# A change to a kernel

A Trainium2 kernel in Tile. Each change is traced through the code before it is run; then its result is given, and at the end why.

## The inputs

From the reference program:

~~~python
kernel_name = 'mk_decoder_preln_d1_seqx_r4_e43b97'
~~~

The reference program's inputs, by name, type and shape:

~~~text
x: float32 [16, 112, 512]
ctx_2048: float32 [16, 375, 512]
mask_BxS2_ik0: int32 [16, 375]
L0_attn_Wq: float32 [512, 512]
L0_attn_Wk: float32 [512, 512]
L0_attn_Wv: float32 [512, 512]
L0_attn_Wo: float32 [512, 512]
L0_attn_Wdown: float32 [32, 32]
L0_attn_Wup: float32 [32, 32]
L0_xattn_Wq: float32 [512, 512]
L0_xattn_bq: float32 [512]
L0_xattn_Wk: float32 [512, 512]
L0_xattn_bk: float32 [512]
L0_xattn_Wv: float32 [512, 512]
L0_xattn_bv: float32 [512]
L0_xattn_Wo: float32 [512, 512]
L0_xattn_bo: float32 [512]
L0_xattn_ln_gamma: float32 [512]
L0_xattn_ln_beta: float32 [512]
L0_xattn_residual_scale: float32 []
L0_ffn_W1: float32 [2048, 512]
L0_ffn_W2: float32 [512, 2048]
L0_ffn_W3: float32 [2048, 512]
~~~

## The kernel

This version passes the check below.

~~~python
import math
from contextlib import ExitStack
import concourse.bass as bass
import concourse.tile as tile
from concourse import mybir
from concourse.bass import ds, ts
from concourse.masks import make_identity
from concourse._compat import with_exitstack
F32 = mybir.dt.float32
I32 = mybir.dt.int32
U8 = mybir.dt.uint8
AF = mybir.ActivationFunctionType
ALU = mybir.AluOpType
AX = mybir.AxisListType
P = 128
B, S, D = 16, 112, 512
S2 = 375
NT = B * S
TT = NT // P
C = D // P
H, DH = 16, 32
HG = 4
KC = 3
KP = S2 // KC
FF = 2048
FC = FF // P
GB = 4
GT = GB * S
NG = B // GB
EPS = 1e-5
LIM = 1e4
SCALE = 1.0 / math.sqrt(DH)
CLIP = 50.0 * math.sqrt(DH)
FB = 2 * P
@with_exitstack
def decoder_layer(
    ctx: ExitStack,
    tc: tile.TileContext,
    x: bass.AP,
    ctx_t: bass.AP,
    mask_t: bass.AP,
    a_wq: bass.AP,
    a_wk: bass.AP,
    a_wv: bass.AP,
    a_wo_t: bass.AP,
    a_down: bass.AP,
    a_up_t: bass.AP,
    c_wq_t: bass.AP,
    c_bq: bass.AP,
    c_wk_t: bass.AP,
    c_bk: bass.AP,
    c_wv_t: bass.AP,
    c_bv: bass.AP,
    c_wo_t: bass.AP,
    c_bo: bass.AP,
    c_gamma: bass.AP,
    c_beta: bass.AP,
    c_rs: bass.AP,
    f_w1_t: bass.AP,
    f_w2_t: bass.AP,
    f_w3_t: bass.AP,
    out: bass.AP,
):
    nc = tc.nc
    keep = ctx.enter_context(tc.tile_pool(name="keep", bufs=1))
    ps = ctx.enter_context(tc.tile_pool(name="ps", bufs=2, space=bass.MemoryType.PSUM))
    def psum(tag, bufs, shape):
        return ps.tile(shape, F32, tag=tag, bufs=bufs, name=tag)
    ident = keep.tile([P, P], F32, name="ident")
    make_identity(nc, ident)
    eps_t = keep.tile([P, 1], F32, name="eps_t")
    nc.gpsimd.memset(eps_t, EPS)
    ones = keep.tile([P, DH], F32, name="ones")
    nc.gpsimd.memset(ones, 1.0)
    xr = keep.tile([P, TT, D], F32, name="xr")
    xyT = keep.tile([P, C, NT], F32, name="xyT")
    for t in range(TT):
        nc.sync.dma_start(out=xr[:, t, :], in_=x[ts(t, P), :])
    both = ExitStack()
    lnp = both.enter_context(tc.tile_pool(name="lnp", bufs=2))
    def ln_stats(src, mv, k):
        st = lnp.tile([P, 6], F32, tag="st", name="st")
        nc.vector.bn_stats(st, src)
        nc.vector.bn_aggr(mv[:, k, :], st)
    def ln_rstd(mv, n):
        rstd = lnp.tile([P, TT], F32, tag="rstd", name="rstd")
        nc.scalar.activation(rstd[:, :n], mv[:, :n, 1], AF.Sqrt, bias=eps_t)
        nc.vector.reciprocal(rstd[:, :n], rstd[:, :n])
        return rstd
    def normalise(dst, src, mv, rstd, k):
        nc.vector.tensor_scalar(
            dst, src, mv[:, k, 0:1], rstd[:, k : k + 1], op0=ALU.subtract, op1=ALU.mult
        )
    def nan_clean(dst, src, fin):
        nc.gpsimd.tensor_scalar(dst, src, LIM, -LIM, op0=ALU.min, op1=ALU.max)
        nc.vector.tensor_scalar(fin, src, 0.0, 0.0, op0=ALU.mult, op1=ALU.is_equal)
        nc.vector.scalar_tensor_tensor(
            dst, in0=src, scalar=0.0, in1=dst, op0=ALU.max, op1=ALU.min
        )
        nc.vector.copy_predicated(dst, fin, src)
    def nan_clean_bounded(dst, src):
        nc.gpsimd.tensor_scalar(dst, src, LIM, -LIM, op0=ALU.min, op1=ALU.max)
        nc.vector.scalar_tensor_tensor(
            dst, in0=src, scalar=0.0, in1=dst, op0=ALU.max, op1=ALU.min
        )
    def to_features(src, t):
        tr = psum("mm", 2, [P, C, P])
        for c in range(C):
            nc.tensor.transpose(tr[:, c, :], src[:, ts(c, P)], ident)
        nc.scalar.copy(xyT[:, :, ts(t, P)], tr)
    def project_tokens(w, t):
        acc = psum("mm", 2, [P, D])
        for c in range(C):
            nc.tensor.matmul(
                acc, xyT[:, c, ts(t, P)], w[:, c, :], start=(c == 0), stop=(c == C - 1)
            )
        return acc
    def score_pair(rows):
        t = psum("sc", 2, [P, 2, 512])
        return t, t[:rows, :, : HG * S].rearrange("p i (j s) -> p i j s", j=HG)
    def weighted_values(y, sums, v, es, first, last):
        n = v.shape[0]
        for j in range(C):
            for i in range(HG):
                nc.tensor.matmul(
                    y[ts(i, DH), j, :],
                    v[:, HG * j + i, :],
                    es(i)[:, j, :],
                    start=first and j == 0,
                    stop=last,
                    skip_group_check=True,
                )
        for i in range(HG):
            nc.tensor.matmul(
                sums[ts(i, DH), :, :], ones[:n, :], es(i), start=first, stop=last
            )
    def store_features(y, sums, b, scale):
        r = lnp.tile([P, C, S], F32, tag="r", name="r", bufs=1)
        nc.vector.reciprocal(r, sums)
        nc.vector.scalar_tensor_tensor(
            xyT[:, :, ts(b, S)], in0=y, scalar=scale, in1=r, op0=ALU.mult, op1=ALU.mult
        )
    def whole_tiles(g):
        return range((g * GT) // P, ((g + 1) * GT) // P)
    xw = both.enter_context(tc.tile_pool(name="xw", bufs=1))
    w_xq = xw.tile([P, C, D], F32, name="w_xq")
    w_xk = xw.tile([P, C, D], F32, name="w_xk")
    w_xv = xw.tile([P, C, D], F32, name="w_xv")
    w_xo = xw.tile([P, C, D], F32, name="w_xo")
    with ExitStack() as scope:
        sw = scope.enter_context(tc.tile_pool(name="sw", bufs=1))
        wq = sw.tile([P, C, D], F32, name="wq")
        wk = sw.tile([P, C, D], F32, name="wk")
        wv = sw.tile([P, C, D], F32, name="wv")
        wo = sw.tile([P, C, D], F32, name="wo")
        bd_down = sw.tile([P, P], F32, name="bd_down")
        bd_up = sw.tile([P, P], F32, name="bd_up")
        nc.gpsimd.memset(bd_down, 0.0)
        nc.gpsimd.memset(bd_up, 0.0)
        for i in range(HG):
            nc.scalar.dma_start(out=bd_down[ts(i, DH), ts(i, DH)], in_=a_down)
            nc.scalar.dma_start(out=bd_up[ts(i, DH), ts(i, DH)], in_=a_up_t)
        with tc.tile_pool(name="raw", bufs=2) as raw:
            for src, dst in ((a_wq, wq), (a_wk, wk), (a_wv, wv), (a_wo_t, wo)):
                w = raw.tile([P, C, D], F32, tag="w", name="w")
                nc.scalar.dma_start(out=w, in_=src.rearrange("(c p) n -> p c n", p=P))
                for m in range(C):
                    acc = psum("mm", 2, [P, D])
                    if dst is wo:
                        nc.tensor.matmul(acc, bd_up, w[:, m, :], start=True, stop=True)
                    else:
                        for j in range(C):
                            nc.tensor.matmul(
                                acc[:, ts(j, P)],
                                w[:, j, ts(m, P)],
                                bd_down,
                                start=True,
                                stop=True,
                            )
                    nc.scalar.copy(dst[:, m, :], acc)
        for w, src in ((w_xk, c_wk_t), (w_xv, c_wv_t), (w_xq, c_wq_t), (w_xo, c_wo_t)):
            nc.sync.dma_start(out=w, in_=src.rearrange("(c p) n -> p c n", p=P))
        qk = scope.enter_context(tc.tile_pool(name="qk", bufs=2))
        att = scope.enter_context(tc.tile_pool(name="att", bufs=4))
        mv1 = lnp.tile([P, TT, 2], F32, tag="mv", name="mv1")
        for t in range(TT):
            ln_stats(xr[:, t, :], mv1, t)
        rstd1 = ln_rstd(mv1, TT)
        for t in range(TT):
            xn = lnp.tile([P, D], F32, tag="xn", name="xn")
            normalise(xn, xr[:, t, :], mv1, rstd1, t)
            to_features(xn, t)
        for g in range(NG):
            qT = qk.tile([P, C, GT], F32, tag="qT", name="qT")
            kT = qk.tile([P, C, GT], F32, tag="kT", name="kT")
            for w, dst in ((wq, qT), (wk, kT)):
                for j in range(C):
                    acc = psum("mm", 2, [P, D])
                    for c in range(C):
                        nc.tensor.matmul(
                            acc[:, :GT],
                            w[:, c, ts(j, P)],
                            xyT[:, c, ts(g, GT)],
                            start=(c == 0),
                            stop=(c == C - 1),
                        )
                    nc.scalar.copy(dst[:, j, :], acc[:, :GT])
            vs = []
            for bl in range(GB):
                b = g * GB + bl
                acc = psum("mm", 2, [P, D])
                for c in range(C):
                    nc.tensor.matmul(
                        acc[:S, :],
                        xyT[:, c, ts(b, S)],
                        wv[:, c, :],
                        start=(c == 0),
                        stop=(c == C - 1),
                    )
                v = att.tile([S, H, DH], F32, tag="v", name="v", bufs=5)
                nc.scalar.copy(v.rearrange("p h r -> p (h r)"), acc[:S, :])
                vs.append(v)
            for bl in range(GB):
                b = g * GB + bl
                scs = [score_pair(S) for _ in range(2)]
                for j in range(C):
                    for i in range(HG):
                        r = ds(i * DH, DH)
                        nc.tensor.matmul(
                            scs[i // 2][1][:, i % 2, j, :],
                            qT[r, j, ts(bl, S)],
                            kT[r, j, ts(bl, S)],
                            start=True,
                            stop=True,
                        )
                eTs = []
                for _, sc in scs:
                    mx = att.tile([S, 2, HG], F32, tag="mx", name="mx")
                    nc.vector.tensor_reduce(mx, sc, AX.X, ALU.max)
                    e = att.tile([S, 2, HG, S], F32, tag="e", name="e", bufs=3)
                    nc.vector.tensor_tensor(
                        e, sc, mx.unsqueeze(3).to_broadcast([S, 2, HG, S]), ALU.subtract
                    )
                    nc.scalar.activation(e, e, AF.Exp, scale=SCALE)
                    for i in range(2):
                        tr = psum("mm", 2, [P, C, P])
                        for j in range(C):
                            nc.tensor.transpose(tr[:S, j, :S], e[:, i, j, :], ident[:S, :S])
                        eT = att.tile([S, HG, S], F32, tag="eT", name="eT", bufs=8)
                        nc.scalar.copy(eT, tr[:S, :, :S])
                        eTs.append(eT)
                y = psum("ys", 2, [P, C, S])
                sums = psum("ys", 2, [P, C, S])
                weighted_values(y, sums, vs[bl], lambda i: eTs[i], True, True)
                store_features(y, sums, b, 1.0)
            tiles = whole_tiles(g)
            mv = lnp.tile([P, TT, 2], F32, tag="mv", name="mv2")
            for k, t in enumerate(tiles):
                acc = project_tokens(wo, t)
                nc.vector.tensor_tensor(xr[:, t, :], acc, xr[:, t, :], ALU.add)
                ln_stats(xr[:, t, :], mv, k)
            rstd = ln_rstd(mv, len(tiles))
            for k, t in enumerate(tiles):
                xn = lnp.tile([P, D], F32, tag="xn", name="xn")
                normalise(xn, xr[:, t, :], mv, rstd, k)
                hs = lnp.tile([P, D], F32, tag="hs", name="hs")
                nan_clean_bounded(hs, xn)
                to_features(hs, t)
    with ExitStack() as scope:
        xc = scope.enter_context(tc.tile_pool(name="xc", bufs=1))
        xp = scope.enter_context(tc.tile_pool(name="xp", bufs=2))
        bq = xc.tile([P, C], F32, name="bq")
        bk = xc.tile([P, C], F32, name="bk")
        nc.scalar.dma_start(out=bq, in_=c_bq)
        nc.scalar.dma_start(out=bk, in_=c_bk)
        rows = {}
        for name, src in (("bv", c_bv), ("bo", c_bo), ("gamma", c_gamma), ("beta", c_beta)):
            rows[name] = xc.tile([P, D], F32, name=name)
            nc.scalar.dma_start(out=rows[name], in_=src.partition_broadcast(P))
        rs = xc.tile([P, 1], F32, name="rs")
        nc.scalar.dma_start(out=rs, in_=c_rs.partition_broadcast(P))
        nc.vector.tensor_scalar(rs, rs, 0.0, 0.3, op0=ALU.max, op1=ALU.min)
        mi = xc.tile([KP, B * KC], I32, name="mi")
        nc.scalar.dma_start(out=mi, in_=mask_t)
        hi = xc.tile([KP, B * KC], F32, name="hi")
        nc.vector.tensor_scalar(hi, mi, 0.5, 2.0 * CLIP, op0=ALU.is_gt, op1=ALU.mult)
        nc.vector.tensor_scalar(hi, hi, -CLIP, None, op0=ALU.add)
        zero = xc.tile([KP, B * KC], F32, name="zero")
        nc.vector.tensor_scalar(zero, hi, 0.0, None, op0=ALU.min)
        def queries(g):
            qT = xp.tile([P, C, GT], F32, tag="qT", name="qT")
            for j in range(C):
                acc = psum("mm", 2, [P, D])
                for c in range(C):
                    nc.tensor.matmul(
                        acc[:, :GT],
                        w_xq[:, c, ts(j, P)],
                        xyT[:, c, ts(g, GT)],
                        start=(c == 0),
                        stop=(c == C - 1),
                    )
                raw = xp.tile([P, GT], F32, tag="qraw", name="raw")
                nc.scalar.activation(raw, acc[:, :GT], AF.Identity, bias=bq[:, j : j + 1])
                fin = xp.tile([P, GT], U8, tag="qfin", name="fin")
                nan_clean(qT[:, j, :], raw, fin)
            return qT
        def keys_values(b):
            craw = xp.tile([P, C, S2], F32, tag="craw", name="craw", bufs=1)
            nc.sync.dma_start(out=craw, in_=ctx_t[b])
            cT = xp.tile([P, C, S2], F32, tag="cT", name="cT")
            for half in range(2):
                fin = xp.tile([P, 2, S2], U8, tag="cfin", name="fin")
                nan_clean(cT[:, ts(half, 2), :], craw[:, ts(half, 2), :], fin)
            kT = xp.tile([P, C, S2], F32, tag="kT", name="kT")
            for half in range(2):
                raw = xp.tile([P, 2, S2], F32, tag="kraw", name="raw")
                for jj in range(2):
                    j = 2 * half + jj
                    acc = psum("mm", 2, [P, D])
                    for c in range(C):
                        nc.tensor.matmul(
                            acc[:, :S2],
                            w_xk[:, c, ts(j, P)],
                            cT[:, c, :],
                            start=(c == 0),
                            stop=(c == C - 1),
                        )
                    nc.scalar.activation(
                        raw[:, jj, :], acc[:, :S2], AF.Identity, bias=bk[:, j : j + 1]
                    )
                fin = xp.tile([P, 2, S2], U8, tag="cfin", name="fin")
                nan_clean(kT[:, ts(half, 2), :], raw, fin)
            v = xp.tile([KP, KC, H, DH], F32, tag="v", name="v")
            for kc in range(KC):
                acc = psum("mm", 2, [P, D])
                for c in range(C):
                    nc.tensor.matmul(
                        acc[:KP, :],
                        cT[:, c, ts(kc, KP)],
                        w_xv[:, c, :],
                        start=(c == 0),
                        stop=(c == C - 1),
                    )
                raw = xp.tile([KP, H, DH], F32, tag="vraw", name="raw")
                nc.vector.tensor_tensor(
                    raw.rearrange("p h r -> p (h r)"), acc[:KP, :], rows["bv"][:KP, :], ALU.add
                )
                fin = xp.tile([KP, H, DH], U8, tag="vfin", name="fin")
                nan_clean(v[:, kc, :, :], raw, fin)
            return kT, v
        def attend(b, qT, kT, v):
            bl = b % GB
            y = psum("ys", 2, [P, C, S])
            sums = psum("ys", 2, [P, C, S])
            for kc in range(KC):
                scs = [score_pair(KP) for _ in range(2)]
                for j in range(C):
                    for i in range(HG):
                        r = ds(i * DH, DH)
                        nc.tensor.matmul(
                            scs[i // 2][1][:, i % 2, j, :],
                            kT[r, j, ts(kc, KP)],
                            qT[r, j, ts(bl, S)],
                            start=True,
                            stop=True,
                        )
                k = b * KC + kc
                es = []
                for _, sc in scs:
                    e = xp.tile([KP, 2, HG, S], F32, tag="e", name="e", bufs=5)
                    nc.vector.tensor_scalar(
                        e, sc, -CLIP, hi[:, k : k + 1], op0=ALU.max, op1=ALU.min
                    )
                    nc.vector.scalar_tensor_tensor(
                        e, in0=sc, scalar=zero[:, k : k + 1], in1=e, op0=ALU.min, op1=ALU.max
                    )
                    nc.scalar.activation(e, e, AF.Exp, scale=SCALE)
                    es.append(e)
                weighted_values(
                    y, sums, v[:, kc, :, :], lambda i: es[i // 2][:, i % 2], kc == 0, kc == KC - 1
                )
            store_features(y, sums, b, 1.0 / (1.0 + 1e-8))
        ahead = keys_values(0)
        for g in range(NG):
            qT = queries(g)
            for b in range(g * GB, (g + 1) * GB):
                kT, v = ahead
                if b + 1 < B:
                    ahead = keys_values(b + 1)
                attend(b, qT, kT, v)
            tiles = whole_tiles(g)
            mvd = lnp.tile([P, TT, 2], F32, tag="mv", name="mvd")
            deltas = []
            for k, t in enumerate(tiles):
                acc = project_tokens(w_xo, t)
                raw = lnp.tile([P, D], F32, tag="xn", name="raw")
                nc.vector.tensor_tensor(raw, acc, rows["bo"], ALU.add)
                d = xp.tile([P, D], F32, tag="d", name="d", bufs=4)
                fin = lnp.tile([P, D], U8, tag="fin", name="fin")
                nan_clean(d, raw, fin)
                nc.vector.tensor_scalar(d, d, rs, None, op0=ALU.mult)
                ln_stats(d, mvd, k)
                deltas.append(d)
            rstd = ln_rstd(mvd, len(tiles))
            mv = lnp.tile([P, TT, 2], F32, tag="mv", name="mv3")
            for k, t in enumerate(tiles):
                d = deltas[k]
                normalise(d, d, mvd, rstd, k)
                nc.gpsimd.tensor_tensor(d, d, rows["gamma"], ALU.mult)
                nc.gpsimd.tensor_tensor(d, d, rows["beta"], ALU.add)
                nc.vector.tensor_tensor(xr[:, t, :], d, xr[:, t, :], ALU.add)
                ln_stats(xr[:, t, :], mv, k)
            rstd = ln_rstd(mv, len(tiles))
            for k, t in enumerate(tiles):
                xn = lnp.tile([P, D], F32, tag="hs", name="xn")
                normalise(xn, xr[:, t, :], mv, rstd, k)
                to_features(xn, t)
    both.close()
    fw = ctx.enter_context(tc.tile_pool(name="fw", bufs=1))
    w1 = fw.tile([P, C, FF], F32, name="w1")
    w3 = fw.tile([P, C, FF], F32, name="w3")
    w2 = fw.tile([P, FC, D], F32, name="w2")
    for q in range(4):
        for w, src in ((w1, f_w1_t), (w3, f_w3_t)):
            nc.sync.dma_start(
                out=w[:, :, ts(q, FF // 4)],
                in_=src[:, ts(q, FF // 4)].rearrange("(c p) f -> p c f", p=P),
            )
    hp = ctx.enter_context(tc.tile_pool(name="hp", bufs=2))
    with tc.tile_pool(name="had", bufs=2) as had:
        h_a = had.tile([P, P], F32, tag="h", name="h_a")
        nc.vector.tensor_copy(h_a, ident)
        n = 1
        while n < P:
            h_b = had.tile([P, P], F32, tag="h", name="h_b")
            a = h_a.rearrange("p (m two n) -> p m two n", two=2, n=n)
            o = h_b.rearrange("p (m two n) -> p m two n", two=2, n=n)
            nc.vector.tensor_tensor(o[:, :, 0, :], a[:, :, 0, :], a[:, :, 1, :], ALU.add)
            nc.vector.tensor_tensor(o[:, :, 1, :], a[:, :, 0, :], a[:, :, 1, :], ALU.subtract)
            h_a = h_b
            n *= 2
        for c in range(FC):
            raw = had.tile([P, D], F32, tag="raw", name="raw")
            nc.scalar.dma_start(out=raw, in_=f_w2_t[ts(c, P), :])
            acc = psum("mm", 2, [P, D])
            nc.tensor.matmul(acc, h_a, raw, start=True, stop=True)
            nc.scalar.activation(w2[:, c, :], acc, AF.Copy, scale=1.0 / math.sqrt(FF))
        n = 1
        while n < FC:
            for m in range(0, FC, 2 * n):
                for u in range(0, n, 2):
                    k = min(2, n)
                    a = w2[:, m + u : m + u + k, :]
                    b_ = w2[:, m + n + u : m + n + u + k, :]
                    diff = had.tile([P, 2, D], F32, tag="diff", name="diff")
                    nc.vector.tensor_tensor(diff[:, :k, :], a, b_, ALU.subtract)
                    nc.vector.tensor_tensor(a, a, b_, ALU.add)
                    nc.scalar.copy(b_, diff[:, :k, :])
            n *= 2
    for f in range(NT // FB):
        hT = hp.tile([P, FC, FB], F32, tag="hT", name="hT")
        for c in range(FC):
            up = psum("sc", 2, [P, 2, 512])
            for half, w in enumerate((w1, w3)):
                for k in range(C):
                    nc.tensor.matmul(
                        up[:, half, :FB],
                        w[:, k, ts(c, P)],
                        xyT[:, k, ts(f, FB)],
                        start=(k == 0),
                        stop=(k == C - 1),
                    )
            gate = hp.tile([P, FB], F32, tag="gate", name="gate")
            nc.scalar.activation(gate, up[:, 0, :FB], AF.Silu)
            nc.vector.tensor_tensor(hT[:, c, :], up[:, 1, :FB], gate, ALU.mult)
        for k in range(FB // P):
            t = f * (FB // P) + k
            acc = psum("mm", 2, [P, D])
            for c in range(FC):
                nc.tensor.matmul(
                    acc, hT[:, c, ts(k, P)], w2[:, c, :], start=(c == 0), stop=(c == FC - 1)
                )
            o = hp.tile([P, D], F32, tag="o", name="o")
            nc.vector.tensor_tensor(o, acc, xr[:, t, :], ALU.add)
            nc.sync.dma_start(out=out[ts(t, P), :], in_=o)
def kernel(**inputs):
    import numpy as np
    import concourse.bacc as bacc
    from concourse.bass_utils import run_bass_kernel_spmd
    a = {k: np.asarray(v) for k, v in inputs.items()}
    laid = {
        "x": a["x"].reshape(NT, D),
        "ctx": a["ctx_2048"].reshape(B, S2, C, P).transpose(0, 3, 2, 1),
        "mask": a["mask_BxS2_ik0"].reshape(B * KC, KP).T,
        "a_wq": a["L0_attn_Wq"],
        "a_wk": a["L0_attn_Wk"],
        "a_wv": a["L0_attn_Wv"],
        "a_wo": a["L0_attn_Wo"].T,
        "a_down": a["L0_attn_Wdown"],
        "a_up": a["L0_attn_Wup"].T,
        "c_wq": a["L0_xattn_Wq"].T,
        "c_bq": a["L0_xattn_bq"].reshape(C, P).T,
        "c_wk": a["L0_xattn_Wk"].T,
        "c_bk": a["L0_xattn_bk"].reshape(C, P).T,
        "c_wv": a["L0_xattn_Wv"].T,
        "c_bv": a["L0_xattn_bv"],
        "c_wo": a["L0_xattn_Wo"].T,
        "c_bo": a["L0_xattn_bo"],
        "c_gamma": a["L0_xattn_ln_gamma"],
        "c_beta": a["L0_xattn_ln_beta"],
        "c_rs": a["L0_xattn_residual_scale"].reshape(1),
        "f_w1": a["L0_ffn_W1"].T,
        "f_w2": a["L0_ffn_W2"].T,
        "f_w3": a["L0_ffn_W3"].T,
    }
    nc = bacc.Bacc("TRN2", target_bir_lowering=False, num_devices=1)
    arrays, args = {}, []
    for name, v in laid.items():
        v = np.ascontiguousarray(v)
        arrays[f"in_{name}"] = v
        args.append(
            nc.dram_tensor(
                f"in_{name}", v.shape, mybir.dt.from_np(v.dtype), kind="ExternalInput"
            ).ap()
        )
    args.append(nc.dram_tensor("out_y", (NT, D), F32, kind="ExternalOutput").ap())
    with tile.TileContext(nc) as tc:
        decoder_layer(tc, *args)
    r = run_bass_kernel_spmd(nc, [arrays], core_ids=[0])
    return r.results[0]["out_y"].reshape(B, S, D)
~~~

## The check

Each version is built for the chip and then run in the instruction-level simulator with its race detector on. The run must end, and the outputs must be finite and agree with the reference within bounds. A version can fail by a data race, a semaphore race, a deadlock, NaN or inf, wrong values, a read of memory that it has not written, or a refusal by the build. The simulator fills memory that was never written with NaN and refuses most reads of bytes that still belong to an earlier tile. Tile gives a tile its slot at its first write; tiles of one tag take their slots in the order in which the code first writes them, while other ready work may be reordered; a deadlock over slots is found when the kernel is built. The race detector takes semaphore waits and drains, with what follows from them, as order. Queue order serves between TensorE's matmuls and transposes, except in the row-tile case below; on another engine it does not order a compute instruction's write after an earlier compute instruction's read, whatever the distance. It also counts as data races, when nothing orders them, two engines on one PSUM bank and 32-partition quadrant, reads included; two matmuls from different row tiles of one tiling mode into one bank and quadrant; and two Pool instructions in which different Q7 cores both read or both write the same 16 partitions, the cores being counted from each operand's start partition. A wait on an engine's compute instruction covers its earlier compute instructions. Most reads of SBUF or PSUM bytes last written under another tensor's name are refused, padding included.

## Change 1, to the kernel above

~~~diff
--- before.py
+++ after.py
@@ -33,7 +33,7 @@
 CLIP = 50.0 * math.sqrt(DH)
 FB = 2 * P
 @with_exitstack
-def decoder_layer(
+def general_layer(
     ctx: ExitStack,
     tc: tile.TileContext,
     x: bass.AP,
@@ -483,6 +483,624 @@
             o = hp.tile([P, D], F32, tag="o", name="o")
             nc.vector.tensor_tensor(o, acc, xr[:, t, :], ALU.add)
             nc.sync.dma_start(out=out[ts(t, P), :], in_=o)
+class Filler:
+    def __init__(self):
+        self.queue = []
+        self.owed = 0.0
+    def add(self, *pieces):
+        self.queue.extend(pieces)
+    def fill(self, us):
+        self.owed += us
+        while self.queue and self.owed > 0:
+            took = next(self.queue[0], None)
+            if took is None:
+                self.queue.pop(0)
+            else:
+                self.owed -= took
+    def drain(self):
+        self.owed = 0.0
+        self.fill(1e9)
+        self.owed = 0.0
+@with_exitstack
+def finite_layer(
+    ctx: ExitStack,
+    tc: tile.TileContext,
+    unfit: bass.AP,
+    x: bass.AP,
+    ctx_t: bass.AP,
+    mask_t: bass.AP,
+    a_wq: bass.AP,
+    a_wk: bass.AP,
+    a_wv: bass.AP,
+    a_wo_t: bass.AP,
+    a_down: bass.AP,
+    a_up_t: bass.AP,
+    c_wq_t: bass.AP,
+    c_bq: bass.AP,
+    c_wk_t: bass.AP,
+    c_bk: bass.AP,
+    c_wv_t: bass.AP,
+    c_bv: bass.AP,
+    c_wo_t: bass.AP,
+    c_bo: bass.AP,
+    c_gamma: bass.AP,
+    c_beta: bass.AP,
+    c_rs: bass.AP,
+    f_w1_t: bass.AP,
+    f_w2_t: bass.AP,
+    f_w3_t: bass.AP,
+    out: bass.AP,
+):
+    nc = tc.nc
+    keep = ctx.enter_context(tc.tile_pool(name="keep", bufs=1))
+    ps = ctx.enter_context(tc.tile_pool(name="ps", bufs=2, space=bass.MemoryType.PSUM))
+    wt = ctx.enter_context(tc.tile_pool(name="wt", bufs=8))
+    ln = ctx.enter_context(tc.tile_pool(name="ln", bufs=2))
+    ev = ExitStack()
+    bigp = ev.enter_context(tc.tile_pool(name="bigp", bufs=6))
+    evp = ev.enter_context(tc.tile_pool(name="evp", bufs=4))
+    def psum(tag, shape):
+        return ps.tile(shape, F32, tag=tag, bufs=2, name=tag)
+    def weight(name):
+        return wt.tile([P, C, D], F32, tag="w", name=name)
+    def big(name):
+        return bigp.tile([P, C, GT], F32, tag="big", name=name)
+    def pair(name):
+        return evp.tile([P, 2, HG, S], F32, tag="e", name=name)
+    def values(name):
+        return evp.tile([P, H, DH], F32, tag="v", name=name, bufs=5)
+    def row(name):
+        return ln.tile([P, D], F32, tag="row", name=name, bufs=4)
+    raws = [weight(n) for n in ("raw_q", "raw_k", "raw_v")]
+    wq, wk, wv, wo = (weight(n) for n in ("wq", "wk", "wv", "wo"))
+    xk = weight("xk")
+    def load_weight(w, src):
+        nc.sync.dma_start(out=w, in_=src.rearrange("(c p) n -> p c n", p=P))
+    xr = keep.tile([P, TT, D], F32, name="xr")
+    def load_x(tiles):
+        for t in tiles:
+            nc.sync.dma_start(out=xr[:, t, :], in_=x[ts(t, P), :])
+    read = [range(0, 4), range(4, 7), range(7, 11), range(11, 14)]
+    whole = [range((g * GT) // P, ((g + 1) * GT) // P) for g in range(NG)]
+    bd_down = keep.tile([P, P], F32, name="bd_down")
+    bd_up = keep.tile([P, P], F32, name="bd_up")
+    nc.gpsimd.memset(bd_down, 0.0)
+    nc.gpsimd.memset(bd_up, 0.0)
+    for i in range(HG):
+        nc.scalar.dma_start(out=bd_down[ts(i, DH), ts(i, DH)], in_=a_down)
+    load_weight(raws[0], a_wq)
+    load_x(read[0])
+    load_weight(raws[1], a_wk)
+    load_weight(raws[2], a_wv)
+    for i in range(HG):
+        nc.scalar.dma_start(out=bd_up[ts(i, DH), ts(i, DH)], in_=a_up_t)
+    load_x(read[1])
+    load_weight(wo, a_wo_t)
+    load_x(read[2])
+    load_x(read[3])
+    load_weight(xk, c_wk_t)
+    ident = keep.tile([P, P], F32, name="ident")
+    make_identity(nc, ident)
+    eps_t = keep.tile([P, 1], F32, name="eps_t")
+    nc.gpsimd.memset(eps_t, EPS)
+    ones = keep.tile([P, P], F32, name="ones")
+    nc.gpsimd.memset(ones, 1.0)
+    xyT = keep.tile([P, C, NT], F32, name="xyT")
+    seen = keep.tile([P, 4 * TT * 2 + (B + NG) * C], F32, name="seen")
+    mv = seen[:, : 4 * TT * 2].rearrange("p (l t s) -> p l t s", l=4, s=2)
+    ssq = seen[:, 4 * TT * 2 :].rearrange("p (b j) -> p b j", j=C)
+    bq = keep.tile([P, C], F32, name="bq")
+    bk = keep.tile([P, C], F32, name="bk")
+    bv = keep.tile([P, C], F32, name="bv")
+    nc.gpsimd.dma_start(out=bq, in_=c_bq)
+    nc.gpsimd.dma_start(out=bk, in_=c_bk)
+    nc.gpsimd.dma_start(out=bv, in_=c_bv.rearrange("(c p) -> p c", p=P))
+    rows = {}
+    for name, src in (("bo", c_bo), ("gamma", c_gamma)):
+        rows[name] = keep.tile([P, D], F32, name=name)
+        nc.gpsimd.dma_start(out=rows[name], in_=src.partition_broadcast(P))
+    rs = keep.tile([P, 1], F32, name="rs")
+    nc.gpsimd.dma_start(out=rs, in_=c_rs.partition_broadcast(P))
+    nc.gpsimd.tensor_scalar(rs, rs, 0.0, 0.3, op0=ALU.max, op1=ALU.min)
+    rs2 = keep.tile([P, 1], F32, name="rs2")
+    nc.gpsimd.tensor_tensor(rs2, rs, rs, ALU.mult)
+    mi = keep.tile([KP, B * KC], I32, name="mi")
+    nc.gpsimd.dma_start(out=mi, in_=mask_t)
+    hi = keep.tile([KP, B * KC], F32, name="hi")
+    nc.gpsimd.tensor_scalar(hi, mi, 0.5, 2.0 * CLIP, op0=ALU.is_gt, op1=ALU.mult)
+    nc.gpsimd.tensor_scalar(hi, hi, -CLIP, None, op0=ALU.add)
+    def stats(src, l, t):
+        st = ln.tile([P, 6], F32, tag="st", name="st")
+        nc.vector.bn_stats(st, src)
+        nc.vector.bn_aggr(mv[:, l, t, :], st)
+    def rstd_of(l, tiles, scale=1.0):
+        rstd = ln.tile([P, TT], F32, tag="rstd", name="rstd", bufs=4)
+        r = rstd[:, : len(tiles)]
+        nc.scalar.activation(
+            r, mv[:, l, tiles[0] : tiles[-1] + 1, 1], AF.Sqrt, bias=eps_t, scale=scale
+        )
+        nc.vector.reciprocal(r, r)
+        return rstd
+    def normalised(l, tiles, rstd, k):
+        xn = row("xn")
+        t = tiles[k]
+        nc.vector.tensor_scalar(
+            xn,
+            xr[:, t, :],
+            mv[:, l, t, 0:1],
+            rstd[:, k : k + 1],
+            op0=ALU.subtract,
+            op1=ALU.mult,
+        )
+        return xn
+    class Norm:
+        def __init__(self, l, tiles):
+            self.l, self.tiles = l, tiles
+        def start(self, with_stats):
+            if with_stats:
+                for t in self.tiles:
+                    stats(xr[:, t, :], self.l, t)
+            self.rstd = rstd_of(self.l, self.tiles)
+            self.xn = [normalised(self.l, self.tiles, self.rstd, k) for k in range(2)]
+        def begin(self):
+            self.start(True)
+            yield 0.0
+        def transposes(self):
+            for k, t in enumerate(self.tiles):
+                tr = psum("mm", [P, C, P])
+                for c in range(C):
+                    nc.tensor.transpose(tr[:, c, :], self.xn[k][:, ts(c, P)], ident)
+                nc.scalar.copy(xyT[:, :, ts(t, P)], tr)
+                if k + 2 < len(self.tiles):
+                    self.xn.append(normalised(self.l, self.tiles, self.rstd, k + 2))
+                yield 0.5
+    def fold(dst, src, bd, turned):
+        for m in range(C):
+            acc = psum("mm", [P, D])
+            if turned:
+                for j in range(C):
+                    nc.tensor.matmul(
+                        acc[:, ts(j, P)], src[:, j, ts(m, P)], bd, start=True, stop=True
+                    )
+            else:
+                nc.tensor.matmul(acc, bd, src[:, m, :], start=True, stop=True)
+            nc.scalar.copy(dst[:, m, :], acc)
+            yield 0.9
+    def features(dst, w, src, n, bias=None):
+        for j in range(C):
+            acc = psum("mm", [P, D])
+            for c in range(C):
+                nc.tensor.matmul(
+                    acc[:, :n], w[:, c, ts(j, P)], src[:, c, :], start=(c == 0), stop=(c == C - 1)
+                )
+            if bias is None:
+                nc.scalar.copy(dst[:, j, :n], acc[:, :n])
+            else:
+                nc.scalar.activation(
+                    dst[:, j, :n], acc[:, :n], AF.Identity, bias=bias[:, j : j + 1]
+                )
+            yield n * 4 / 600.0
+    def squares(src, n, k):
+        for j in range(C):
+            junk = ln.tile([P, GT], F32, tag="r", name="junk")
+            nc.vector.tensor_tensor_reduce(
+                junk[:, :n],
+                src[:, j, :n],
+                src[:, j, :n],
+                1.0,
+                0.0,
+                ALU.mult,
+                ALU.add,
+                ssq[:, k, j : j + 1],
+            )
+    def token_rows(dst, w, src):
+        n = src.shape[2]
+        acc = psum("mm", [P, D])
+        for c in range(C):
+            nc.tensor.matmul(
+                acc[:n, :], src[:, c, :], w[:, c, :], start=(c == 0), stop=(c == C - 1)
+            )
+        nc.scalar.copy(dst[:n].rearrange("p h r -> p (h r)"), acc[:n, :])
+    def project(w, t):
+        acc = psum("mm", [P, D])
+        for c in range(C):
+            nc.tensor.matmul(
+                acc, xyT[:, c, ts(t, P)], w[:, c, :], start=(c == 0), stop=(c == C - 1)
+            )
+        return acc
+    def scores(k_of, q_of, rows_):
+        scs = [psum("sc", [P, 2, 512]) for _ in range(2)]
+        views = [
+            s[:rows_, :, : HG * S].rearrange("p i (j s) -> p i j s", j=HG) for s in scs
+        ]
+        for j in range(C):
+            for i in range(HG):
+                nc.tensor.matmul(
+                    views[i // 2][:, i % 2, j, :], k_of(i, j), q_of(i, j), start=True, stop=True
+                )
+        return views
+    def weighted_values(y, sums, v, es, first, last):
+        n = v.shape[0]
+        for j in range(C):
+            for i in range(HG):
+                nc.tensor.matmul(
+                    y[ts(i, DH), j, :],
+                    v[:, HG * j + i, :],
+                    es[i // 2][:n, i % 2, j, :],
+                    start=first and j == 0,
+                    stop=last,
+                    skip_group_check=True,
+                )
+        for i in range(HG):
+            nc.tensor.matmul(
+                sums[ts(i, DH), :, :], ones[:n, :DH], es[i // 2][:n, i % 2], start=first, stop=last
+            )
+    def store_features(y, sums, b, scale):
+        r = ln.tile([P, C, S], F32, tag="r", name="r")
+        nc.vector.reciprocal(r, sums)
+        nc.vector.scalar_tensor_tensor(
+            xyT[:, :, ts(b, S)], in0=y, scalar=scale, in1=r, op0=ALU.mult, op1=ALU.mult
+        )
+    class Group:
+        def __init__(self, g):
+            self.g, self.v = g, []
+        def queries(self):
+            self.q = big("qT")
+            yield from features(self.q, wq, xyT[:, :, ts(self.g, GT)], GT)
+        def keys(self):
+            self.k = big("kT")
+            yield from features(self.k, wk, xyT[:, :, ts(self.g, GT)], GT)
+        def values(self, bls):
+            for bl in bls:
+                v = values("v")
+                token_rows(v[:S], wv, xyT[:, :, ds(self.g * GT + bl * S, S)])
+                self.v.append(v)
+                yield 3.5
+    def after_self(tiles, norm):
+        for t in tiles:
+            acc = project(wo, t)
+            nc.vector.tensor_tensor(xr[:, t, :], acc, xr[:, t, :], ALU.add)
+            stats(xr[:, t, :], norm.l, t)
+            yield 3.5
+        norm.start(False)
+        beta = row("beta")
+        nc.gpsimd.dma_start(out=beta, in_=c_beta.partition_broadcast(P))
+        for t in tiles:
+            nc.gpsimd.tensor_tensor(xr[:, t, :], xr[:, t, :], beta, ALU.add)
+    def self_attention(b, grp, f, us):
+        bl = b % GB
+        scs = scores(
+            lambda i, j: grp.q[ds(i * DH, DH), j, ts(bl, S)],
+            lambda i, j: grp.k[ds(i * DH, DH), j, ts(bl, S)],
+            S,
+        )
+        es = []
+        for sc in scs:
+            mx = ln.tile([S, 2, HG], F32, tag="mx", name="mx")
+            nc.vector.reduce_max(mx, sc, axis=AX.X)
+            e = pair("e")[:S]
+            nc.vector.tensor_tensor(
+                e, sc, mx.unsqueeze(3).to_broadcast([S, 2, HG, S]), ALU.subtract
+            )
+            nc.scalar.activation(e, e, AF.Exp, scale=SCALE)
+            es.append(e)
+        f.fill(0.35 * us)
+        eTs = []
+        for e, share in zip(es, (0.2, 0.2)):
+            tr = psum("sc", [P, 2, 512])
+            trv = tr[:S, :, : HG * S].rearrange("p i (j s) -> p i j s", j=HG)
+            for i in range(2):
+                for j in range(C):
+                    nc.tensor.transpose(trv[:, i, j, :], e[:, i, j, :], ident[:S, :S])
+            eT = pair("eT")
+            nc.scalar.copy(eT[:S], trv)
+            eTs.append(eT)
+            f.fill(share * us)
+        y = psum("ys", [P, C, S])
+        sums = psum("ys", [P, C, S])
+        weighted_values(y, sums, grp.v[bl][:S], eTs, True, True)
+        store_features(y, sums, b, 1.0)
+        f.drain()
+    class Keys:
+        def __init__(self, b):
+            self.b, self.v = b, []
+            self.c = big("cT")
+            nc.sync.dma_start(out=self.c[:, :, :S2], in_=ctx_t[b])
+        def keys(self):
+            self.k = big("kT")
+            yield from features(self.k, xk, self.c[:, :, :S2], S2, bk)
+            squares(self.k, S2, self.b)
+        def values(self):
+            for kc in range(KC):
+                v = values("v")
+                token_rows(v[:KP], xv, self.c[:, :, ts(kc, KP)])
+                self.v.append(v)
+                yield 3.5
+    class Queries:
+        def __init__(self, g):
+            self.g = g
+        def pieces(self):
+            self.q = big("qT")
+            yield from features(self.q, xq, xyT[:, :, ts(self.g, GT)], GT, bq)
+            squares(self.q, GT, B + self.g)
+    def output_bias():
+        rep = row("rep")
+        repv = rep.rearrange("p (c m) -> p c m", c=C)
+        for c in range(C):
+            nc.gpsimd.tensor_scalar(repv[:, c, :], ones, bv[:, c : c + 1], None, op0=ALU.mult)
+        yield 0.0
+        acc = psum("mm", [P, D])
+        for c in range(C):
+            nc.tensor.matmul(
+                acc, repv[:, c, :], xo[:, c, :], start=(c == 0), stop=(c == C - 1)
+            )
+        nc.vector.tensor_tensor(rows["bo"], acc, rows["bo"], ALU.add)
+        yield 3.5
+    def after_cross(tiles, norm):
+        ds_ = []
+        for t in tiles:
+            acc = project(xo, t)
+            d = row("d")
+            nc.vector.tensor_tensor(d, acc, rows["bo"], ALU.add)
+            stats(d, 2, t)
+            ds_.append(d)
+            yield 3.5
+        rstd = rstd_of(2, tiles, rs2)
+        nc.vector.tensor_scalar(
+            rstd[:, : len(tiles)], rstd[:, : len(tiles)], rs, None, op0=ALU.mult
+        )
+        for k, t in enumerate(tiles):
+            d = ds_[k]
+            nc.vector.scalar_tensor_tensor(
+                d,
+                in0=d,
+                scalar=mv[:, 2, t, 0:1],
+                in1=rows["gamma"],
+                op0=ALU.subtract,
+                op1=ALU.mult,
+            )
+            nc.vector.scalar_tensor_tensor(
+                xr[:, t, :],
+                in0=d,
+                scalar=rstd[:, k : k + 1],
+                in1=xr[:, t, :],
+                op0=ALU.mult,
+                op1=ALU.add,
+            )
+            stats(xr[:, t, :], norm.l, t)
+        norm.start(False)
+    class Cross:
+        def __init__(self):
+            self.late = None
+        def step(self, b, kc, q, keys):
+            bl = b % GB
+            scs = scores(
+                lambda i, j: keys.k[ds(i * DH, DH), j, ts(kc, KP)],
+                lambda i, j: q[ds(i * DH, DH), j, ts(bl, S)],
+                KP,
+            )
+            n = b * KC + kc
+            es = []
+            for sc in scs:
+                e = pair("e")
+                nc.vector.tensor_scalar(
+                    e[:KP], sc, -CLIP, hi[:, n : n + 1], op0=ALU.max, op1=ALU.min
+                )
+                nc.scalar.activation(e[:KP], e[:KP], AF.Exp, scale=SCALE)
+                es.append(e)
+            self.finish()
+            self.late = (b, kc, keys.v[kc][:KP], es)
+        def finish(self):
+            if self.late is None:
+                return
+            b, kc, v, es = self.late
+            self.late = None
+            if kc == 0:
+                self.y = psum("ys", [P, C, S])
+                self.sums = psum("ys", [P, C, S])
+            weighted_values(self.y, self.sums, v, es, kc == 0, kc == KC - 1)
+            if kc == KC - 1:
+                store_features(self.y, self.sums, b, 1.0 / (1.0 + 1e-8))
+    class Hidden:
+        def __init__(self, f):
+            self.f, self.t = f, None
+        def pieces(self, chunks):
+            for c in chunks:
+                if self.t is None:
+                    self.t = fw.tile([P, FC, FB], F32, tag="hT", name="hT", bufs=2)
+                up = psum("sc", [P, 2, 512])
+                for half, w in enumerate((w1, w3)):
+                    for k in range(C):
+                        nc.tensor.matmul(
+                            up[:, half, :FB],
+                            w[c // C][:, k, ts(c % C, P)],
+                            xyT[:, k, ts(self.f, FB)],
+                            start=(k == 0),
+                            stop=(k == C - 1),
+                        )
+                gate = ln.tile([P, FB], F32, tag="r", name="gate")
+                nc.scalar.activation(gate, up[:, 0, :FB], AF.Silu)
+                nc.vector.tensor_tensor(self.t[:, c, :], up[:, 1, :FB], gate, ALU.mult)
+                yield 3.5
+    w1, w3 = [], []
+    def load_ffn(n):
+        for q in range(len(w1), n):
+            for ws, src in ((w1, f_w1_t), (w3, f_w3_t)):
+                w = weight("f")
+                load_weight(w, src[:, ts(q, D)])
+                ws.append(w)
+    pe = ctx.enter_context(tc.manual_schedule(engines={mybir.EngineType.PE}))
+    f = Filler()
+    n1 = [Norm(0, r) for r in read]
+    n2 = [Norm(1, r) for r in whole]
+    n3 = [Norm(3, r) for r in whole]
+    grp = [Group(g) for g in range(NG)]
+    n1[0].start(True)
+    f.add(fold(wq, raws[0], bd_down, True))
+    f.add(n1[0].transposes(), grp[0].queries())
+    f.add(fold(wk, raws[1], bd_down, True), grp[0].keys())
+    f.add(fold(wv, raws[2], bd_down, True), grp[0].values(range(GB)))
+    f.drain()
+    xv = weight("xv")
+    xq = weight("xq")
+    xo = weight("xo")
+    kv = []
+    qs = []
+    def lay(b, us, *pieces):
+        f.add(*pieces)
+        self_attention(b, grp[b // GB], f, us)
+    n1[1].start(True)
+    lay(0, 13, n1[1].transposes(), grp[1].queries())
+    lay(1, 12, grp[1].keys())
+    lay(2, 11, fold(wo, wo, bd_up, False), grp[1].values(range(2)))
+    load_weight(xv, c_wv_t)
+    load_weight(xq, c_wq_t)
+    load_weight(xo, c_wo_t)
+    n1[2].start(True)
+    lay(3, 9, n1[2].transposes(), grp[1].values(range(2, GB)))
+    lay(4, 10, after_self(whole[0], n2[0]))
+    lay(5, 12, grp[2].queries())
+    lay(6, 14, grp[2].keys(), n2[0].transposes())
+    n1[3].start(True)
+    lay(7, 16, n1[3].transposes(), grp[2].values(range(GB)))
+    lay(8, 14, after_self(whole[1], n2[1]))
+    lay(9, 12, grp[3].queries())
+    lay(10, 14, grp[3].keys(), n2[1].transposes())
+    lay(11, 14, grp[3].values(range(GB)))
+    kv.append(Keys(0))
+    lay(12, 14, after_self(whole[2], n2[2]), output_bias())
+    lay(13, 12, kv[0].keys(), n2[2].transposes())
+    lay(14, 11, kv[0].values())
+    kv.append(Keys(1))
+    qs.append(Queries(0))
+    lay(15, 12, qs[0].pieces())
+    load_ffn(2)
+    cross = Cross()
+    n3w = None
+    hidden = [Hidden(n) for n in range(NT // FB)]
+    for b in range(B):
+        g, bl = divmod(b, GB)
+        us = 0.0
+        if b + 2 < B:
+            kv.append(Keys(b + 2))
+        if b + 1 < B:
+            f.add(kv[b + 1].keys())
+            us += 20.5
+        if bl == 0:
+            if g == 0:
+                f.add(after_self(whole[3], n2[3]))
+            elif g < 3:
+                f.add(after_cross(whole[g - 1], n3[g - 1]))
+            us += 13.0 if g < 3 else 0.0
+        if b + 1 < B:
+            f.add(kv[b + 1].values())
+        if bl == 2:
+            if g < 3:
+                f.add(n2[3].transposes() if g == 0 else n3[g - 1].transposes())
+                us += 2.0
+            if g + 1 < NG:
+                qs.append(Queries(g + 1))
+                f.add(qs[g + 1].pieces())
+                us += 12.0
+        if b == B - 1:
+            f.add(after_cross(whole[2], n3[2]))
+            us += 10.5
+        for kc in range(KC):
+            cross.step(b, kc, qs[g].q, kv[b])
+            f.fill(us / KC)
+        f.drain()
+    cross.finish()
+    ev.close()
+    fw = ctx.enter_context(tc.tile_pool(name="fw", bufs=1, reuse_waits="tile"))
+    w2 = fw.tile([P, FC, D], F32, name="w2")
+    def hadamard():
+        h_a = ident
+        n = 1
+        while n < P:
+            h_b = keep.tile([P, P], F32, name=f"h{n}") if n == P // 2 else (bd_up, bd_down)[
+                (n.bit_length()) % 2
+            ]
+            a = h_a.rearrange("p (m two n) -> p m two n", two=2, n=n)
+            o = h_b.rearrange("p (m two n) -> p m two n", two=2, n=n)
+            nc.vector.tensor_tensor(o[:, :, 0, :], a[:, :, 0, :], a[:, :, 1, :], ALU.add)
+            nc.vector.tensor_tensor(o[:, :, 1, :], a[:, :, 0, :], a[:, :, 1, :], ALU.subtract)
+            h_a = h_b
+            n *= 2
+        for c in range(FC):
+            raw = row("raw")
+            nc.scalar.dma_start(out=raw, in_=f_w2_t[ts(c, P), :])
+            acc = psum("mm", [P, D])
+            nc.tensor.matmul(acc, h_a, raw, start=True, stop=True)
+            nc.scalar.activation(w2[:, c, :], acc, AF.Copy, scale=1.0 / math.sqrt(FF))
+            yield 0.9
+        n = 1
+        while n < FC:
+            for m in range(0, FC, 2 * n):
+                for u in range(n):
+                    a = w2[:, m + u, :]
+                    b_ = w2[:, m + n + u, :]
+                    diff = row("diff")
+                    nc.vector.tensor_tensor(diff, a, b_, ALU.subtract)
+                    nc.vector.tensor_tensor(a, a, b_, ALU.add)
+                    nc.scalar.copy(b_, diff)
+            n *= 2
+    def output(blk):
+        for k in range(FB // P):
+            t = blk.f * (FB // P) + k
+            acc = psum("mm", [P, D])
+            for c in range(FC):
+                nc.tensor.matmul(
+                    acc,
+                    blk.t[:, c, ts(k, P)],
+                    w2[:, c, :],
+                    start=(c == 0),
+                    stop=(c == FC - 1),
+                )
+            o = row("o")
+            nc.vector.tensor_tensor(o, acc, xr[:, t, :], ALU.add)
+            nc.sync.dma_start(out=out[ts(t, P), :], in_=o)
+            yield 13.7
+    load_ffn(4)
+    had = hadamard()
+    last = after_cross(whole[3], n3[3])
+    for _ in last:
+        pass
+    for _ in n3[2].transposes():
+        pass
+    for _ in hidden[0].pieces(range(FC)):
+        pass
+    for _ in hidden[1].pieces(range(4)):
+        pass
+    for _ in n3[3].transposes():
+        pass
+    for c in range(4, FC):
+        next(had, None)
+        next(had, None)
+        for _ in hidden[1].pieces([c]):
+            pass
+    for _ in had:
+        pass
+    good = ln.tile([P, seen.shape[1]], F32, tag="good", name="good", bufs=1)
+    nc.vector.tensor_scalar(good, seen, 0.0, 0.0, op0=ALU.mult, op1=ALU.is_equal)
+    count = ln.tile([P, 1], F32, tag="count", name="count", bufs=1)
+    nc.vector.tensor_reduce(count, good, axis=AX.X, op=ALU.min)
+    total = psum("ys", [P, C, S])
+    nc.tensor.matmul(total[:1, 0, :1], count, ones[:, :1], start=True, stop=True)
+    nc.vector.tensor_scalar(unfit, total[:1, 0, :1], P - 0.5, None, op0=ALU.is_lt)
+    for blk in range(NT // FB):
+        for _ in output(hidden[blk]):
+            pass
+        if blk + 2 < NT // FB:
+            for _ in hidden[blk + 2].pieces(range(FC)):
+                pass
+@with_exitstack
+def decoder_layer(ctx: ExitStack, tc: tile.TileContext, *args):
+    nc = tc.nc
+    flag = ctx.enter_context(tc.tile_pool(name="flag", bufs=1))
+    unfit = flag.tile([1, 1], I32, name="unfit")
+    finite_layer(tc, unfit, *args)
+    with tc.If(nc.values_load(unfit, min_val=0, max_val=1, skip_runtime_bounds_check_because="a comparison gives 0 or 1") > 0):
+        general_layer(tc, *args)
 def kernel(**inputs):
     import numpy as np
     import concourse.bacc as bacc
~~~

### Trace

1. Hunks.
 - The old layer is renamed `general_layer`.
 - `Filler` is a host-side queue of generators.
 - `finite_layer` has new pools: `keep`, `wt` (tag `w`, 8), `ln` (tag `row`, 4; `r`, 2; `rstd`, 4), `bigp` (6), `evp` (`e` 4, `v` 5), and PSUM tags `mm`, `sc`, `ys` with two buffers each. It adds a finiteness record `seen` and PE order fixed by `tc.manual_schedule(engines={mybir.EngineType.PE})`.
 - The new `decoder_layer` runs `finite_layer`, then `general_layer` under `tc.If` on `unfit`.

2. PSUM space. `mm` is 2 KiB in two slots (2 banks), `sc` is two banks in two slots (4), and `ys` takes 2 (C*S*4 = 1792 bytes each). That makes 8 banks, exactly what the Trainium skill's PSUM page gives per partition. `general_layer` opens its own `ps` after the first one closes.

3. SBUF space, in bytes per partition.
 - `keep`: `xr` 28672, `xyT` 28672, `bd_*` 1024, `ident` 512, `ones` 512, `h64` 512, `seen` 768, `rows` 4096, `mi` and `hi` 384, six small tiles 192. Sum 65344.
 - `wt`: 8 * 8192 = 65536.
 - `ln`: `row` 8192, `r` 3584, `rstd` 256, `st` 64, `mx` 64, `good` 768, `count` 32. Sum 12960.
 - `bigp` 43008; `evp` 14336 + 10240.
 - Total 211424, plus 32 for `unfit`, is 211456. The limit of 224 - 16 KiB is about 208 KiB, so it fits. Later `fw` needs 32768 + 32768 = 65536, below the 67584 that `ev.close()` gives back.

4. Tag `w`. The first eight tiles are three raws, `wq`, `wk`, `wv`, `wo`, `xk`. `xv`, `xq`, `xo` take the raw slots after the folds. `load_ffn(2)` needs four slots: `wq`, `wk`, `wv` are done by lay 11, and `wo` ends in `after_self(whole[3])` at cross b = 0. That piece needs no FFN weight, so no cycle follows. `load_ffn(4)` waits in the same way on `xo`, whose last use is `after_cross(whole[3])`.

5. Tag `big`, 6 slots. Around b = 2 the live tiles are q0, k2, c3, c4, k3, q1, which is six. At b = 3 they are q0, q1, k3, c4, c5, k4, again six. Each next tile follows a release earlier in PE order.

6. Tag `v`, 5 slots. At lay 7 the last value tile of group 1 is live with four new ones: five. At cross b = 2 each fill gets 34.5/3 = 11.5. The first fill emits four key pieces (10) and one value, giving 3 + 1 = 4 live. After step kc = 1, `finish` has consumed value 0, so 2 + 3 = 5. It holds. Tag `e` holds two late and two current tiles: four.

7. `xyT` columns. `n1[0]` covers 0..511 and group 0 reads 0..447. Group 1 reads 448..895 after `n1[1]` (512..895). `store_features` writes only columns of finished queries. `after_cross(whole[0])` is emitted after `step(4, 0)`, whose `finish` stores b = 3. No column is overwritten too early.

8. Does the early beta add disturb `n2`? `norm.start(False)` normalises only k = 0 and 1. Then `nc.gpsimd.tensor_tensor(xr[:, t, :], xr[:, t, :], beta, ALU.add)` covers all tiles, and `transposes` later normalises k + 2 from `xr` with beta already in it, while `mv` has none. That is a value fault wherever beta is not zero. The printed lines do not show beta's values, so this stays a possible fault.

9. Tag `row`, 4 slots, followed in code order.
 - Lay 4: two `xn` of `n2[0]` and `beta`, three live; the `xn` are consumed in lay 6.
 - Lay 12: two `xn`, `beta`, `rep`, four live.
 - b = 4: `n2[3]` was transposed at b = 2, so three `d` fit; then the `xn` follow as `d` tiles are released.
 - b = 8: `n3[0]` was transposed at b = 6, so four `d` fit.
 - b = 15: `f.add(after_cross(whole[2], n3[2]))` is drained; its end calls `norm.start(False)`, which writes `n3[2].xn[0]` and `xn[1]`.

10. Who releases those two rows? Only `n3[2].transposes()`. In the loop the call is `n3[g - 1].transposes()` under `if g < 3`, thus `n3[0]` at g = 1 and `n3[1]` at g = 2. `n3[2]` is transposed only after the line `for _ in last: pass`.

11. What does `last` need? `last = after_cross(whole[3], n3[3])`, where `whole[3]` is range(1344 // 128, 1792 // 128) = range(10, 14), four tiles. Each trip does `acc = project(xo, t)`, `d = row("d")`, an add into `d`, and `ds_.append(d)`. All four `d` stay live until `rstd_of(2, tiles, rs2)` has statistics of tile 13. Demand is 2 `xn` + 4 `d` = 6 rows against `bufs=4`.

12. Run it by hand.
 - t = 10: `d` takes the third slot.
 - t = 11: `d` takes the fourth.
 - t = 12: `acc` gets a `mm` slot, because the t = 10 add released it. The add into the third `d` finds no row slot.
 - t = 13: `acc` gets the other `mm` slot, released by the t = 11 add. Its add queues behind the third `d`.
 - PE then reaches `n3[2].transposes()`, which needs `tr = psum("mm", [P, C, P])`. Both `mm` slots hold the accumulators of tiles 12 and 13.

13. Can the cycle open? The third `d` waits for `xn[0]` or `xn[1]`, or for the first two `d`. The first two wait for `rstd`, thus for the statistics of tiles 12 and 13. The `xn` rows wait for the transposes, which wait for an `mm` slot held until the third `d` is written. Could the transposes run earlier? `mm` tiles are first written in code order, so `tr` comes after the accumulators of 12 and 13, and PE order is manual as well. The `hadamard` rows come later still. Nothing frees a slot.

14. The tail. `seen` is fully written: all four `mv` layers over 14 tiles and `ssq` rows 0..19. The count matmul sums 128 ones against 127.5, and `unfit` is written before `values_load`. These places add no earlier fault.

15. Weighing. The beta order in step 8 needs a finished run and nonzero beta. The row shortage in steps 11 to 13 depends on no data and arises on every schedule, so the builder should meet it first, as a slot deadlock. Forecast: the version fails with a deadlock over tags `row` and `mm` at `after_cross(whole[3], n3[3])`.

Verdict before the run: it deadlocks (chance of passing: 4 in 100).

### Result

The version deadlocked.

~~~text
DeadlockException: Deadlock detected!
Tile d_5699 (needed by I-5700, InstTensorTensor from kernel.py::844) is waiting for a slot of tag 'row' of pool 'ln' (bufs=4); all of that tag's slots are held by d_5679, d_5689, xn_5633, xn_5635.
Tile mm_5745 (needed by I-5746, InstMatmult from kernel.py::652) is waiting for a slot of tag 'mm' (without tag= or offset=, a tile's tag is its name) of pool 'ps' (bufs=2); all of that tag's slots are held by mm_5694, mm_5704.
If the tiles on a line above must be live at the same time, raise bufs= for their tag or give some of them another tag.
  line 1145, in kernel: with tile.TileContext(nc) as tc:
~~~

## Trying a fix

Steps 9 to 13 found it. Tag `row` (bufs=4) is full with xn_5633 and xn_5635, the rows of `n3[2]`, plus d_5679 and d_5689; d_5699 waits, while mm_5694 and mm_5704 hold the two `mm` slots that mm_5745 of `n3[2].transposes()` needs. The transposes must come before `last` is run.

~~~diff
--- before.py
+++ after.py
@@ -1064,7 +1064,7 @@
     had = hadamard()
     last = after_cross(whole[3], n3[3])
+    for _ in n3[2].transposes():
+        pass
     for _ in last:
-        pass
-    for _ in n3[2].transposes():
         pass
     for _ in hidden[0].pieces(range(FC)):
~~~

With the transposes first, all `xn` rows of `n3[2]` are released, so the four `d` of `whole[3]` fit four slots. The transposes write `xyT` columns 896 to 1279, already projected, while `last` reads 1280 to 1791, so no data is lost. No space is added. The main risk is the beta order of step 8, which the deadlock hid: it gives wrong values if beta is not zero. Later tags look balanced. Chance of passing: 70 in 100.

The patched version gave wrong values.

~~~text
output 0 (16, 112, 512): relative error 2.074e-02 (under 2e-2 is asked for); farthest at (6, 19, 203): -2.306493043899536 for -2.6913235187530518
~~~

### A second try, on top of the first

The run shows that the first fault is gone and that the one it hid, named in step 8, now shows. The relative error is 2.074e-02 against 2e-2, farthest at (6, 19, 203). Token 6 * 112 + 19 = 691 lies in tile 5, and `whole[1]` is tiles 3 to 6, so its k is 2. `norm.start(False)` normalises only k = 0 and 1. `after_self` then adds `beta` to every tile of `xr`, and `transposes` later normalises k = 2 and 3 from those sums with the older mean and rstd. Cross queries thus see beta times rstd too much. The repair must add beta after the last `normalised` of `n2` and before `after_cross` takes its statistics. The end of `Norm.transposes`, for l = 1 only, meets both for all four groups.

~~~diff
--- before.py
+++ after.py
@@ -655,4 +655,9 @@
                     self.xn.append(normalised(self.l, self.tiles, self.rstd, k + 2))
                 yield 0.5
+            if self.l == 1:
+                beta = row("beta")
+                nc.gpsimd.dma_start(out=beta, in_=c_beta.partition_broadcast(P))
+                for t in self.tiles:
+                    nc.gpsimd.tensor_tensor(xr[:, t, :], xr[:, t, :], beta, ALU.add)
     def fold(dst, src, bd, turned):
         for m in range(C):
@@ -764,8 +769,4 @@
             yield 3.5
         norm.start(False)
-        beta = row("beta")
-        nc.gpsimd.dma_start(out=beta, in_=c_beta.partition_broadcast(P))
-        for t in tiles:
-            nc.gpsimd.tensor_tensor(xr[:, t, :], xr[:, t, :], beta, ALU.add)
     def self_attention(b, grp, f, us):
         bl = b % GB
~~~

All `n2` normalisations now read `xr` without beta, and each group's sum is finished by a drain before its `after_cross`: `n2[3]` at b = 2, the others earlier. Beta is still added once per tile. Its row is taken when the group's `xn` rows are being released, and lay 12 needs three rows instead of four, so no new shortage of `row` is seen. The remaining risk is a second value error or a race that this result covers. Chance of passing: 91 in 100.

The patched version passed the check.

The first run confirms that the new tail order opens the deadlock; the second, that moving the beta add brings the values within bounds. The beta move was not run alone, and nothing ran on a chip. The patch cures both faults for the check and gives up no part of the change. "The transposes must come before `last` is run" is too strong: after its second trip two `mm` slots and the rows would still suffice.

## Why change 1 failed

Two rules decide the case. A row stays held until its last reader has run, so a burst that needs its slot fits only if that reader can run without waiting for the burst. Here the reader was issued after the burst, and its `tr` needed an `mm` slot while both were held by accumulators whose adds waited for rows; this follows from the `bufs` of the two tags, the order of first writes and the manual PE order. At b = 8 the predecessor `n3[0]` had been transposed at b = 6, and at b = 15 `n3[1]` at b = 10. Only the tail lacked this.

A mean and rstd fit only the data from which they were taken, so a later term may be added only after the last normalisation that uses them. This follows from `normalised`, which reads `xr` when it is called, two tiles ahead of the transposes. Before the change, `general_layer` normalised all tiles of a group from unaltered `xr`, and added beta to `d`, after `d` had been normalised.

On a chip. The build stops while the instructions are being ordered, so no program exists and nothing reaches a chip.

The trace in hindsight. Steps 9 to 13 decided the first run, and the message bore out their count.

Step 8 called the beta order a possible fault that needs nonzero beta. The first try's run showed it as wrong values, and the patched version, with the add after the transposes, passed. Step 15 weighed the two rightly: the builder met the deadlock first.

Step 14 holds on a recount: layer 0 covers tiles 0 to 13, layers 1, 2 and 3 use `whole`, whose ranges are 0–2, 3–6, 7–9 and 10–13, and `ssq` rows 0 to 19 are written. The space sums of steps 2 and 3 are not contradicted by any run.

To carry over. When a shared tag holds rows across pipeline stages, count the rows still awaiting their reader at each hand-written tail sequence, not only inside the steady loop, and check whether that reader can run before the next burst needs the slots, through every other tag that it writes; emitting it before the burst is the plain way. When a term is added in place, check that every delayed reader that needs the old value comes first.
